# A change to a kernel

A Trainium2 kernel in raw Bass. Each change is traced through the code before it is run; then its result is given, and at the end why.

## The inputs

From the reference program:

~~~python
kernel_name = 'mk_xattn_ffn_d1_seqx_r4_061e3f'
~~~

The reference program's inputs, by name, type and shape:

~~~text
x: float32 [16, 100, 512]
ctx_2048: float32 [16, 361, 512]
itok_BxS_0_1023: int32 [16, 100]
L0_xattn_W_kvc: float32 [512, 128]
L0_xattn_W_dq: float32 [512, 192]
L0_xattn_W_uq: float32 [192, 2048]
L0_xattn_W_qr: float32 [192, 1024]
L0_xattn_W_uk: float32 [128, 2048]
L0_xattn_W_kr: float32 [128, 64]
L0_xattn_W_uv: float32 [128, 2048]
L0_xattn_W_o: float32 [2048, 512]
L0_ffn_gate_w: float32 [1408, 512]
L0_ffn_up_w: float32 [1408, 512]
L0_ffn_down_w: float32 [512, 1408]
L0_ffn_gate_s: float32 [1408]
L0_ffn_up_s: float32 [1408]
L0_ffn_down_s: float32 [512]
~~~

## The kernel

This version passes the check below. Parts that the changes do not touch are left out, as marked.

~~~python
from contextlib import ExitStack
import numpy as np
import concourse.bass as bass
from concourse import mybir
F32 = mybir.dt.float32
F32R = mybir.dt.float32r
I32 = mybir.dt.int32
BF16 = mybir.dt.bfloat16
ALU = mybir.AluOpType
ACT = mybir.ActivationFunctionType
AX = mybir.AxisListType
P = 128
NB, LQ, LK, D = 16, 100, 361, 512
H, HD, R = 16, 128, 64
KVC, QC = 128, 192
LOOKBACK = 8
WIN = LOOKBACK + 1
NEG = -1e30
# ... lines 19 to 21 left out
KC = D // P
TOK = NB * LQ
GQ = 14
GR = GQ * WIN
GROUPS = 3
GSTART = (0, 13, 26)
STEP = 40
STEPS = 8
TB = STEP * STEPS
BLOCKS = TOK // TB
BG = STEPS * GROUPS
ALLG = BLOCKS * BG
PERIOD = 5
HH = H // 2
SR = GQ * HH
LT = 80
NLT = TB // LT
ROW = KVC + R
KT = 3
TROWS = KT * P
# ... lines 42 to 53 left out
def build(nc, a):
    with ExitStack() as whole:
        def sb(name, shape, dt=F32, stack=whole):
            return stack.enter_context(nc.sbuf_tensor(name, shape, dt))
        def sem(name):
            return whole.enter_context(nc.semaphore(name))
        table = nc.dram_tensor("kv_table", [NB * TROWS, ROW], F32, kind="Internal").ap()
        x1 = nc.dram_tensor("x1_rows", [TOK, D], F32, kind="Internal").ap()
        ps = whole.enter_context(nc.psum_tensor("ps", [P, 8, 512], F32))
        ident = sb("ident", [P, P])
        rows = sb("rows", [LT, NLT, D])
        with ExitStack() as plain:
            rowsT32 = sb("rowsT32", [P, KC, TB], F32, plain)
            four32 = sb("four32", [P, KC, TB], F32, plain)
        rowsT = sb("rowsT", [P, KC, TB], F32R)
        four = sb("four", [P, KC, TB], F32R)
        ln_q = NormStage("lnq", sb, sem, rows, rowsT32, None, ps, ident)
        ln_f = NormStage("lnf", sb, sem, rows, rowsT, four, ps, ident)
        sums = [sb(f"residual{i}", [LT, D]) for i in range(2)]
        scale = sb("ffn_scale", [P, 2 * IC + KC])
# ... lines 74 to 80 stand in the diff
            for name, shape, dt in (("h_hi", [P, IC, TB], F32R), ("h_lo", [P, IC, TB], F32R),
                                    ("silu", [P, 2, TB], F32), ("hidden", [P, 2, TB], F32),
                                    ("yT", [P, KC, TB], F32), ("hi_back", [P, IC - FRONT, WR], F32R)):
                ffn[name] = sb(name, shape, dt, places)
                width += shape[1] * shape[2]
            sb("ffn_gap", [P, 2 * H * D - width], F32, places)
            with ExitStack() as plain:
                ffn["raw"] = sb("ffn_raw", [P, IC, WR], F32, plain)
            ffn["lo"] = sb("ffn_lo", [P, IC, WR], F32R, places)
# ... lines 90 to 92 left out
        for name, shape, dt in (
            ("wvo_hi", [P, H, D], F32R), ("wvo_lo", [P, H, D], F32R),
            ("wl_hi", [P, H, P], F32R), ("wl_lo", [P, H, P], F32R), ("wl_2", [P, H, P], F32R),
            ("wr_hi", [P, H, R], F32R), ("wr_lo", [P, H, R], F32R), ("wr_2", [P, H, R], F32R),
            ("wdq", [P, KC, 2 * P], F32),
            ("mask", [SR, GR], F32), ("other", [P, SR], BF16), ("blocks", [P, GROUPS * GR], BF16),
            ("cosq", [GR, PERIOD * GROUPS, R // 2], F32),
            ("sinq", [GR, PERIOD * GROUPS, R], F32), ("idx_all", [GR, ALLG], I32),
# ... lines 101 to 120 stand in the diff
        def sem(name):
            return ctx.enter_context(nc.semaphore(name))
        RAWS = 4
        UQ, UK, UV, QR, WO = 0, 2 * P, 3 * P, 4 * P, 5 * P
        HW = WO + D
# ... lines 126 to 132 stand in the diff
            base = sb("row_base", [GR, ALLG], F32, index)
            joff = sb("joff", [GR, 1], F32, index)
            segf = sb("segf", [GR, ALLG], F32, index)
            key = sb("key", [GR, ALLG], F32, index)
            empty = sb("empty", [GR, ALLG], F32, index)
# ... lines 138 to 150 stand in the diff
        cosk = sb("cosk", [P, KT, R // 2])
        sink = sb("sink", [P, KT, R])
        wkv_raw = four[:, :, 0:ROW]
        wkvcT = four[:, :, ROW:ROW + P]
# ... lines 155 to 162 stand in the diff
        pad, sums, mean, ctx_hi, ctx_lo = (sem(s) for s in ("pad", "sums", "mean", "ctx_hi", "ctx_lo"))
        mm, part_ev, tab_sum, rope_c, rope_s, tab_done = (
            sem(s) for s in ("mm", "part_ev", "tab_sum", "rope_c", "rope_s", "tab_done"))
        tab_out = [sem(f"tab_out{i}") for i in range(2)]
# ... lines 167 to 177 stand in the diff
            @block.sync
            def _(sp):
                def load_ctx(n, i):
                    sp.dma_start(raw[i][:, :, 0:LK], a["ctxT"][bass.ds(n, 1), :, :, :].rearrange("o p c k -> (o p) c k")
                                 ).then_inc(ctx_in[i], 16)
                def load_head(n, i):
                    sp.dma_start(hw[i][:, :], a["head_w"][bass.ds(n, 1), :, :].rearrange("o p c -> (o p) c")
# ... lines 185 to 201 stand in the diff
                        n = 4 * q + i + 2
                        sp.wait_ge(v_mm, n - 1)
                        sp.wait_ge(r_lo, 2 * n - 2)
                        load_head(n, i % 2)
                        sp.wait_ge(mm, n - 1)
                        load_ctx(n + 2, i)
                for n in (H - 2, H - 1):
# ... lines 209 to 229 stand in the diff
                                           cosk[:, :, :], ALU.mult).then_inc(rope_c, 1)
                        pool.tensor_tensor(rs[:, :, 32 * hf:32 * hf + 32],
                                           t[:, :, KVC + 32 - 32 * hf:KVC + 64 - 32 * hf],
                                           sink[:, :, 32 * hf:32 * hf + 32], ALU.mult).then_inc(rope_s, 1)
                    pool.wait_ge(rope_c, 2 * n + 2)
                    pool.wait_ge(rope_s, 2 * n + 2)
                    pool.tensor_tensor(t[:, :, KVC:ROW], rc[:, :, :], rs[:, :, :], ALU.add).then_inc(tab_done, 1)
# ... lines 237 to 258 stand in the diff
                        act.wait_ge(mm, n - 1)
                    for c in range(KC):
                        act.activation(hi[i % 2][:, c, 0:LK], raw[i][:, c, 0:LK], ACT.Copy,
                                       accum_out=ksum[i % 2][:, c:c + 1]).then_inc(sums, 1)
                    act.wait_ge(sums, KC * (n + 1))
                    act.activation(raw[i][:, :, LK:LK + 1], ksum[i % 2][:, :].rearrange("p (c o) -> p c o", o=1),
                                   ACT.Copy, scale=1.0 / LK).then_inc(mean, 1)
# ... lines 266 to 328 stand in the diff
                def low_weights(n, q, i):
                    dve.wait_ge(part_ev, n + 1)
                    if not isinstance(n, int) or n >= 2:
                        dve.wait_ge(tab_out[i % 2], 16 * (2 * q + i // 2))
                    b = 3 * (i % 2)
                    dve.tensor_tensor(tab[i % 2][:, :, :], ps[:, b:b + 3, 0:ROW], part[i % 2][:, :, :],
                                      ALU.add).then_inc(tab_sum, 1)
# ... lines 336 to 368 stand in the diff
                for c in range(KC):
                    last = pe.matmul(ps[:, 7, c * R:(c + 1) * R], wkvcT[:, c, :], wkr[:, :],
# ... lines 371 to 379 stand in the diff
                    def high(t, c):
                        return pe.matmul(ps[:, b + t, 0:2 * ROW], hi[i % 2][:, c, t * P:(t + 1) * P],
                                         wkv[:, c, :], start=(c == 0), stop=(c == KC - 1),
                                         skip_group_check=True)
# ... lines 384 to 389 stand in the diff
                            pe.matmul(ps[:, b + t, 0:ROW], lo[i][:, c, t * P:(t + 1) * P],
                                      wkv[:, c, 0:ROW], start=False, stop=False, skip_group_check=True)
                        last = high(t, KC - 1)
                    last.then_inc(mm, 1)
                    hd = hw[i % 2]
                    pe.wait_ge(hw_in[i % 2], 16 * (2 * q + i // 2 + 1))
                    if later or n >= 1:
# ... lines 397 to 412 stand in the diff
        self.st = sb(f"{tag}_st", [LT, NLT, 6])
        self.mv = sb(f"{tag}_mv", [LT, NLT, 2])
        self.var = sb(f"{tag}_var", [LT, NLT])
        self.rstd = sb(f"{tag}_rstd", [LT, NLT])
        self.power = sb(f"{tag}_power", [LT, NLT])
        self.stats_ok, self.power_ok, self.aggr_ok, self.var_ok, self.rstd_ok, self.norm_ok, self.turned, \
            self.hi_ok, self.lo_ok = (
                sem(f"{tag}_{s}") for s in ("stats", "power", "aggr", "var", "rstd", "norm", "turned", "hi", "lo"))
        self.read = self.hi_ok if t_lo is None else self.lo_ok
        self.c4, self.c1 = Count(NLT), Count(1)
    def stats(self, dve, b, t):
        dve.bn_stats(self.st[:, t, :], self.rows[:, t, :]).then_inc(self.stats_ok, 1)
    def variance(self, dve, b):
        dve.wait_ge(self.stats_ok, self.c4(b, NLT))
# ... lines 427 to 429 left out
        dve.wait_ge(self.aggr_ok, self.c4(b, NLT))
        dve.tensor_scalar(self.var[:, :], self.mv[:, :, 1], EPS, None, ALU.add).then_inc(self.var_ok, 1)
    def root(self, pool, b):
        pool.wait_ge(self.power_ok, self.c1(b, 1))
        pool.wait_ge(self.var_ok, self.c1(b, 1))
        pool.tensor_tensor(self.rstd[:, :], self.var[:, :], self.power[:, :], ALU.pow).then_inc(self.rstd_ok, 1)
    def normalise(self, dve, b, t):
        dve.wait_ge(self.rstd_ok, self.c1(b, 1))
        dve.tensor_scalar(self.rows[:, t, :], self.rows[:, t, :], self.mv[:, t, 0:1],
                          self.rstd[:, t:t + 1], ALU.subtract, ALU.mult).then_inc(self.norm_ok, 1)
    def turn(self, pe, b, t, banks):
        pe.wait_ge(self.norm_ok, self.c4(b, t + 1))
        if t >= 2:
            pe.wait_ge(self.read, self.c4(b, t - 1))
        for c in range(KC):
            last = pe.transpose(self.ps[:, banks[t % 2], c * LT:(c + 1) * LT],
                                self.rows[:, t, c * P:(c + 1) * P], self.ident[0:LT, 0:LT])
        last.then_inc(self.turned, 1)
    def _bank(self, t, banks):
        return self.ps[:, banks[t % 2], 0:KC * LT].rearrange("p (c t) -> p c t", c=KC)
    def high(self, act, b, t, banks):
        act.wait_ge(self.turned, self.c4(b, t + 1))
        act.activation(self.t_hi[:, :, t * LT:(t + 1) * LT], self._bank(t, banks), ACT.Copy).then_inc(self.hi_ok, 1)
    def low(self, dve, b, t, banks):
        dve.wait_ge(self.hi_ok, self.c4(b, t + 1))
# ... lines 455 to 457 left out
    def piece(self, dve, b, n, x_in, loads=1):
# ... lines 459 to 474 left out
class Residual:
    def __init__(self, tag, sem, rows, src, dst):
        self.src, self.dst, self.rows = src, dst, rows
        self.loaded = [sem(f"{tag}_in{i}") for i in range(2)]
        self.summed = sem(f"{tag}_sum")
        self.stored = [sem(f"{tag}_out{i}") for i in range(2)]
    def _tile(self, ap, b, t):
        return ap[bass.ds(b * TB + t * LT, LT), :]
    def load(self, sp, b, t, fresh=False):
# ... lines 484 to 486 left out
        sp.dma_start(self.rows[i][:, :], self._tile(self.src, b, t)).then_inc(self.loaded[i], 16)
    def store(self, sp, b, t):
        sp.wait_ge(self.summed, Count(NLT)(b, t + 1))
        sp.dma_start(self._tile(self.dst, b, t), self.rows[t % 2][:, :]).then_inc(self.stored[t % 2], 16)
    def start(self, sp, b, fresh=False):
# ... lines 492 to 499 left out
                self.load(sp, b, t + 3)
    def add(self, dve, b, t, done, bank):
        i = t % 2
        dve.wait_ge(self.loaded[i], b * 32 + 16 * (t // 2) + 16)
        dve.wait_ge(done, Count(NLT)(b, t + 1))
        dve.tensor_tensor(self.rows[i][:, :], bank, self.rows[i][:, :], ALU.add).then_inc(self.summed, 1)
# ... lines 506 to 512 stand in the diff
        return ctx.enter_context(nc.semaphore(name))
    E = 2 * GROUPS
    qc_hi, qc_lo, q2_hi, q2_lo = (four[:, i, :] for i in range(4))
    kvg = sb("gathered", [GR, SLOTS, GROUPS, ROW])
    ktn = [sb(f"key_latT{i}", [P, GROUPS * GR]) for i in range(2)]
    ktr = [sb(f"key_ropeT{i}", [P, 2, GROUPS * GR]) for i in range(2)]
# ... lines 519 to 531 left out
    ctx.enter_context(nc.sbuf_tensor("shared_space", [P, 2 * E * GR + 4 * GROUPS * SR + 16], F32))
# ... lines 533 to 538 left out
    ex = [sb(f"score_exp{i}", [SR, E, WIN]) for i in range(2)]
    tot = sb("exp_sum", [SR, E])
    inv = sb("exp_inv", [SR, E])
    pn = sb("prob", [SR, E, WIN])
    zeros = sem("zeros")
    res = Residual("res", sem, sums, a["x"], x1)
# ... lines 545 to 552 stand in the diff
        sem(s) for s in ("t_mm", "t_ev", "s_mm", "s_red", "s_scl", "s_max", "s_sub", "s_exp",
                         "s_sum", "s_inv", "s_pn", "pf_ok"))
    p_mm, p_ev, av_mm, lat_ev = (sem(s) for s in ("p_mm", "p_ev", "av_mm", "lat_ev"))
    oh_ok, ol_ok, o_mm, oT_act, oT_dve, bt_mm = (
        sem(s) for s in ("oh_ok", "ol_ok", "o_mm", "oT_act", "oT_dve", "bt_mm"))
    c1, c2, c4, c8, c16, c12, c24 = (Count(n) for n in (1, 2, NLT, STEPS, 16, 12, 24))
# ... lines 559 to 582 left out
    def split_high(act, c):
        act.wait_ge(ffn_in[c], 16)
        act.activation(ffn_high(ffn, c), ffn["raw"][:, c, :], ACT.Copy).then_inc(whi_ok, 1)
    def split_low(dve, c):
        dve.wait_ge(whi_ok, c + 1)
        dve.tensor_tensor(ffn["lo"][:, c, :], ffn["raw"][:, c, :], ffn_high(ffn, c).bitcast(F32),
                          ALU.subtract).then_inc(wlo_ok, 1)
    @block.sync
    def _(sp):
        def body(b, first, last):
            sp.wait_ge(ln.turned, c4(b, NLT))
            if not last:
                sp.dma_start(rows[:, :, :], a["x"][bass.ds((b + 1) * TB, TB), :]
                             .rearrange("(t p) d -> p t d", p=LT)).then_inc(x_in, 16)
# ... lines 597 to 647 left out
            pool.tensor_copy(idx[:, :], w["idx_all"][:, bass.ds(b * BG, BG)]).then_inc(idx_ok, 1)
# ... lines 649 to 665 left out
    def _(pe):
# ... lines 667 to 709 left out
        def turn_probs(b, s):
# ... lines 711 to 713 left out
            for g in range(GROUPS):
                for e in range(2):
                    at = (g % 2) * 2 * SR + e * SR
# ... lines 717 to 719 left out
        def values(b, s):
# ... lines 721 to 723 left out
            for g in range(GROUPS):
                at = (g % 2) * 2 * SR
# ... lines 726 to 728 left out
        def body(b, first, last_block):
            pe.wait_ge(qc_lo_ok, c2(b, 2))
# ... lines 731 to 734 left out
            for o in range(4, len(q_out)):
                if o >= 20 and not first:
                    pe.wait_ge(res.summed, c4(b - 1, o - 19))
                if o == 22:
                    pe.wait_ge(q_act, c12(b, 10))
                    pe.wait_ge(q_dve, c12(b, 10))
                    turn_keys(b, 0)
                query(b, o)
            pe.wait_ge(q_act, c12(b, 11))
            pe.wait_ge(q_dve, c12(b, 11))
            turn_keys(b, 1)
            pe.wait_ge(q_act, c12(b, 12))
            pe.wait_ge(q_dve, c12(b, 12))
# ... lines 748 to 750 left out
            for s in range(STEPS):
# ... lines 752 to 757 left out
                if s + 4 < STEPS:
                    turn_keys(b, s + 4)
                for t in tiles_at(s):
                    if last_block:
                        ln_f.turn(pe, 0, t, (2, 3))
                    else:
# ... lines 764 to 773 stand in the diff
                    cols = slice(m * P, (m + 1) * P)
                    parts = (("wvo_hi", o_hi), ("wvo_hi", o_lo), ("wvo_lo", o_hi))
                    for n, (wt, xs) in enumerate(parts):
                        last = pe.matmul(ps[:, 4 + m, 0:TB], w[wt][:, h, cols], xs[h % 2][:, :],
                                         start=(h == 0 and n == 0), stop=(h == H - 1 and n == 2))
                last.then_inc(o_mm, 1)
        blocks_of(pe, body)
    @block.scalar
    def _(act):
        def split_compressed(b):
            for m, dst in enumerate((qc_hi, q2_hi)):
                act.wait_ge(qc_mm, c2(b, m + 1))
                act.activation(dst[:, :], ps[:, m, 0:TB], ACT.Copy).then_inc(qc_hi_ok, 1)
        def take_keys(b, s):
# ... lines 788 to 792 left out
            act.activation(ktr[s % 2][R:P, 1, :], ps[0:R, key_bank(s) + 1, 0:GROUPS * GR], ACT.Copy).then_inc(t_ev, 1)
# ... lines 794 to 796 left out
        def take_probs(b, s):
            act.wait_ge(p_mm, c8(b, s + 1))
            act.activation(pt[s % 2][:, 0:4 * SR], ps[0:GR, 4, 0:4 * SR], ACT.Copy).then_inc(p_ev, 1)
            act.activation(pt[s % 2][:, 4 * SR:6 * SR], ps[0:GR, 5, 0:2 * SR], ACT.Copy).then_inc(p_ev, 1)
        def take_values(b, s):
            act.wait_ge(av_mm, c8(b, s + 1))
            for g in range(GROUPS):
                q0 = s * STEP + GSTART[g]
                at = (g % 2) * 2 * SR
                if g:
                    act.wait_ge(lat_ev, c24(b, 3 * s + g))
                act.activation(
                    q_lat[:, :, q0:q0 + GQ, :].rearrange("p e q i -> p e (q i)"),
                    ps[:, 6 + g // 2, at:at + 2 * SR].rearrange("p (e r) -> p e r", e=2),
                    ACT.Copy).then_inc(lat_ev, 1)
        def high_latent(b, h):
            if h >= 2:
# ... lines 814 to 821 stand in the diff
                act.wait_ge(q_mm, c24(b, o + 1))
                act.activation(q_dst(o), ps[:, q_bank(o), 0:TB], ACT.Copy).then_inc(q_act, 1)
            take_keys(b, 1)
            exps(b, 0)
            take_keys(b, 2)
            for s in range(STEPS):
# ... lines 828 to 848 left out
            for m in (0, 2):
                act.activation(oT[:, m, :], ps[:, 4 + m, 0:TB], ACT.Copy).then_inc(oT_act, 1)
        blocks_of(act, body)
    @block.vector
    def _(dve):
        def split_compressed(b):
            for m, (hi, lo) in enumerate(((qc_hi, qc_lo), (q2_hi, q2_lo))):
                dve.wait_ge(qc_hi_ok, c2(b, m + 1))
                dve.tensor_tensor(lo[:, :], ps[:, m, 0:TB], hi[:, :].bitcast(F32),
                                  ALU.subtract).then_inc(qc_lo_ok, 1)
        def window(b, s):
# ... lines 860 to 865 left out
            dve.scalar_tensor_tensor(
# ... lines 867 to 870 left out
                op0=ALU.mult, op1=ALU.add).then_inc(s_scl, 1)
# ... lines 872 to 874 left out
            dve.tensor_tensor(sd[s % 2][:, :, :], sa[:, :, :],
                              mx[:, :].unsqueeze(2).to_broadcast([SR, E, WIN]),
                              ALU.subtract).then_inc(s_sub, 1)
        def probs(b, s):
            dve.wait_ge(s_exp, c8(b, s + 1))
            dve.tensor_reduce(tot[:, :], ex[s % 2][:, :, :], AX.X, ALU.add).then_inc(s_sum, 1)
# ... lines 881 to 883 left out
            dve.tensor_tensor(pn[:, :, :], ex[s % 2][:, :, :],
                              inv[:, :].unsqueeze(2).to_broadcast([SR, E, WIN]),
                              ALU.mult).then_inc(s_pn, 1)
# ... lines 887 to 889 left out
            dve.tensor_tensor(
# ... lines 891 to 893 left out
                .to_broadcast([SR, E, GQ, WIN]), ALU.mult).then_inc(pf_ok, 1)
        def low_latent(b, h):
            dve.wait_ge(oh_ok, c16(b, h + 1))
            dve.tensor_tensor(o_lo[h % 2][:, :], q_lat[:, h % 2, :, h // 2], o_hi[h % 2][:, :].bitcast(F32),
                              ALU.subtract).then_inc(ol_ok, 1)
        adds, stats = (5, 7, 13, 17), (3, 9, 15, 21)
        def next_norm(b, last, piece):
            if last:
                ln_f.piece(dve, 0, piece, ffn_x_in)
# ... lines 903 to 910 stand in the diff
                if o in adds and not first:
                    add_back(dve, b - 1, adds.index(o))
                if o in stats:
                    next_norm(b, last, stats.index(o))
            window(b, 0)
            probs(b, 0)
# ... lines 917 to 935 left out
            for m in (1, 3):
                dve.tensor_copy(oT[:, m, :], ps[:, 4 + m, 0:TB]).then_inc(oT_dve, 1)
        blocks_of(dve, body)
    return res, turn_back, add_back, ffn_x_in, split_high, split_low, wlo_ok
def build_ffn(nc, block, ctx, a, ffn, ps, ident, x1, rows, rowsT, four, ln, sums, scale, attention,
              low_mass, low_any, low_flag):
    def sem(name):
        return ctx.enter_context(nc.semaphore(name))
    w_lo, h_hi, h_lo, act_g, hf, oT = (ffn[s] for s in ("lo", "h_hi", "h_lo", "silu", "hidden", "yT"))
    xT_hi, xT_lo = rowsT, four
    attn_res, attn_turn_back, attn_add_back, x_in, split_high, split_low, wlo_ok = attention
    s_in, tail_in, tail_out = sem("scale_in"), sem("tail_in"), sem("tail_out")
    mass_ok, any_step, any_mm, flag_ok = (sem(s) for s in ("mass_ok", "any_step", "any_mm", "flag_ok"))
    res = Residual("fres", sem, sums, x1, a["out"])
    g_mm, u_mm, silu_ok, hf_ok, hh_ok, hl_ok, d_mm, d_act, d_dve, y_mm = (
        sem(s) for s in ("g_mm", "u_mm", "silu_ok", "hf_ok", "hh_ok", "hl_ok", "d_mm", "d_act", "d_dve", "y_mm"))
# ... lines 952 to 1067 left out
    def _(act):
# ... lines 1069 to 1076 left out
        def high(b, c):
            act.wait_ge(hf_ok, cI(b, c + 1))
            act.activation(h_hi[:, c, :], hf[:, c % 2, :], ACT.Copy).then_inc(hh_ok, 1)
# ... lines 1080 to 1111 left out
    def _(dve):
# ... lines 1113 to 1117 left out
        def low(b, c):
# ... lines 1119 to 1170 left out
def constants():
    import numpy as np
    f = np.float32
    half = R // 2
# ... lines 1175 to 1178 left out
    first = np.array([s * STEP + g for s in range(TOK // STEP) for g in GSTART])
# ... lines 1180 to 1183 left out
    other = (query < GQ) & (query != (np.arange(SR) // HH)[None, :])
    blocks = (query < GQ) & (query == (np.arange(GR) // WIN)[None, :])
# ... lines 1186 to 1202 left out
    tok, first, arrays = constants()
# ... lines 1204 to 1233 left out
~~~

## The check

Each version is built for the chip and then run in the instruction-level simulator with its race detector on. The run must end, and the outputs must be finite and agree with the reference within bounds. A version can fail by a data race, a semaphore race, a deadlock, NaN or inf, wrong values, a read of memory that it has not written, or a refusal by the build. The simulator fills memory that was never written with NaN and refuses most reads of bytes that still belong to an earlier tile.

## Change 1, to the kernel above

~~~diff
--- before.py
+++ after.py
@@ -74,7 +74,7 @@
         low_mass = sb("low_mass", [P, IC])
         low_any = sb("low_any", [P, 1])
         low_flag = sb("low_flag", [1, 1], I32)
-        qc_mm = sem("qc_mm")
+        qc = [sem(name) for name in ("qc_mm", "qc_hi_ok", "qc_lo_ok")]
         ffn = {}
         with ExitStack() as places:
             width = 0
@@ -101,20 +101,20 @@
             ("neg_all", [SR, ALLG * WIN], F32),
         ):
             w[name] = sb(name, shape, dt)
-        build_setup(nc, a, w, ps, ident, table, rows, rowsT32, four32, ln_q, qc_mm)
+        build_setup(nc, a, w, ps, ident, table, rows, rowsT32, four32, four, ln_q, qc)
         with ExitStack() as ctx:
             with nc.Block() as block:
                 shared = build_attention(nc, block, ctx, a, w, ffn, ps, ident, table, x1, rows, rowsT32, four,
-                                         ln_q, ln_f, sums, qc_mm)
+                                         ln_q, ln_f, sums, qc)
                 build_ffn(nc, block, ctx, a, ffn, ps, ident, x1, rows, rowsT, four, ln_f, sums, scale, shared,
                           low_mass, low_any, low_flag)
-def compress(pe, b, m, w, rowsT, ps, ln, qc_mm):
+def compress(pe, b, m, bank, w, rowsT, ps, ln, qc_mm):
     pe.wait_ge(ln.hi_ok, Count(NLT)(b, NLT))
     for c in range(KC):
-        last = pe.matmul(ps[:, m, 0:TB], w["wdq"][:, c, m * P:(m + 1) * P], rowsT[:, c, :],
+        last = pe.matmul(ps[:, bank, 0:TB], w["wdq"][:, c, m * P:(m + 1) * P], rowsT[:, c, :],
                          start=(c == 0), stop=(c == KC - 1))
     last.then_inc(qc_mm, 1)
-def build_setup(nc, a, w, ps, ident, table, rows, rowsT, four, ln, qc_mm):
+def build_setup(nc, a, w, ps, ident, table, rows, rowsT, four, four_r, ln, qc):
     with ExitStack() as ctx:
         def sb(name, shape, dt=F32, stack=ctx):
             return stack.enter_context(nc.sbuf_tensor(name, shape, dt))
@@ -126,7 +126,7 @@
         with ExitStack() as plain:
             raw = [sb(f"ctx_raw{i}", [P, KC, TROWS], F32, plain) for i in range(RAWS)]
         lo = [sb(f"ctx_lo{i}", [P, KC, TROWS], F32R) for i in range(RAWS)]
-        hi = [sb("ctx_hi0", [P, KC, TROWS], F32R)]
+        hi = [sb(f"ctx_hi{i}", [P, KC, TROWS], F32R) for i in range(2)]
         ksum = [sb(f"ctx_sum{i}", [P, KC]) for i in range(2)]
         with ExitStack() as index:
             segp = sb("segp", [GR, ALLG], I32, index)
@@ -138,13 +138,12 @@
             over = sb("over", [GR, ALLG], F32, index)
             other32 = sb("other32", [P, SR], F32, index)
             blocks32 = sb("blocks32", [P, GR], F32, index)
-        hi.append(sb("ctx_hi1", [P, KC, TROWS], F32R))
+        keyh = sb("keyh", [SR, ALLG, WIN])
         part = [sb(f"tab_part{i}", [P, KT, ROW]) for i in range(2)]
         tab = [sb(f"tab{i}", [P, KT, ROW]) for i in range(2)]
         segh = sb("segh", [SR, ALLG], I32)
         seghf = sb("seghf", [SR, ALLG])
         joff9 = sb("joff9", [SR, WIN])
-        keyh = sb("keyh", [SR, ALLG, WIN])
         zero = sb("zero", [P, KC, TROWS - LK - 1])
         rc = sb("rope_cos", [P, KT, R])
         rs = sb("rope_sin", [P, KT, R])
@@ -155,8 +154,9 @@
         wkr = sb("wkr", [P, R])
         wkv = sb("wkv", [P, KC, 2 * ROW], F32R)
         hw = [sb(f"head_w{i}", [P, HW]) for i in range(2)]
-        w_in, kr_in, seg_in, rk_in, const_in, mask_in = (
-            sem(s) for s in ("w_in", "kr_in", "seg_in", "rk_in", "const_in", "mask_in"))
+        w_in, kr_in, seg_in, rk_in, const_in, mask_in, ident_in, wdq_in = (
+            sem(s) for s in ("w_in", "kr_in", "seg_in", "rk_in", "const_in", "mask_in", "ident_in", "wdq_in"))
+        qc_mm, qc_hi_ok, qc_lo_ok = qc
         ctx_in = [sem(f"ctx_in{i}") for i in range(RAWS)]
         hw_in = [sem(f"head_in{i}") for i in range(2)]
         fold, fold_ev, wkv_hi, wkv_lo = (sem(s) for s in ("fold", "fold_ev", "wkv_hi", "wkv_lo"))
@@ -167,11 +167,11 @@
         l_mm, l_hi, l_lo, v_mm, v_hi, v_lo, r_hi, r_lo = (
             sem(s) for s in ("l_mm", "l_hi", "l_lo", "v_mm", "v_hi", "v_lo", "r_hi", "r_lo"))
         chain, x_in = sem("index_chain"), sem("first_rows_in")
-        index_ok, done_mark = sem("index_ok"), sb("done_mark", [1, 1])
-        def turns(eng, turn, first=0):
-            for n in range(4):
-                turn(n, 0, n)
-            with eng.Fori(1, NB // 4) as q:
+        LN_BANK = 6
+        def turns(eng, turn):
+            for n in range(8):
+                turn(n, n // 4, n % 4)
+            with eng.Fori(2, NB // 4) as q:
                 for i in range(4):
                     turn(4 * q + i, q, i)
         with nc.Block() as block:
@@ -185,17 +185,17 @@
                                  ).then_inc(hw_in[i], 16)
                 sp.dma_start(wkvcT, a["wkvcT"].rearrange("p (c k) -> p c k", c=KC)).then_inc(kr_in, 16)
                 sp.dma_start(wkr[:, :], a["wkr"]).then_inc(kr_in, 16)
+                load_ctx(0, 0)
                 sp.dma_start(wkv_raw[:, :, 0:KVC], a["wkvc"]).then_inc(w_in, 16)
-                load_ctx(0, 0)
+                load_head(0, 0)
+                load_ctx(1, 1)
                 for dst, name in ((segp, "segp"), (segh, "segh"), (base, "row_base"), (joff, "joff"), (joff9, "joff9")):
                     sp.dma_start(dst[:, :], a[name]).then_inc(seg_in, 16)
+                sp.dma_start(rows[:, :, :], a["x"][0:TB, :].rearrange("(t p) d -> p t d", p=LT)).then_inc(x_in, 16)
+                load_head(1, 1)
+                load_ctx(2, 2)
                 sp.dma_start(other32[:, :], a["other"]).then_inc(mask_in, 16)
                 sp.dma_start(blocks32[:, :], a["blocks"]).then_inc(mask_in, 16)
-                load_ctx(1, 1)
-                load_head(0, 0)
-                sp.dma_start(rows[:, :, :], a["x"][0:TB, :].rearrange("(t p) d -> p t d", p=LT)).then_inc(x_in, 16)
-                load_ctx(2, 2)
-                load_head(1, 1)
                 load_ctx(3, 3)
                 with sp.Fori(0, NB // 4 - 1) as q:
                     for i in range(4):
@@ -209,21 +209,18 @@
                     sp.wait_ge(v_mm, n - 1)
                     sp.wait_ge(r_lo, 2 * n - 2)
                     load_head(n, n % 2)
-                sp.wait_ge(const_in, 80)
+                sp.wait_ge(const_in, 48)
             @block.gpsimd
             def _(pool):
                 pool.memset(zero[:, :, :], 0.0).then_inc(pad, 1)
                 pool.dma_start(cosk[:, :, :], a["cosk"]).then_inc(rk_in, 16)
                 pool.dma_start(sink[:, :, :], a["sink"]).then_inc(rk_in, 16)
-                pool.dma_start(ident[:, :], a["ident"]).then_inc(const_in, 16)
-                pool.dma_start(w["mask"][:, :], a["mask"]).then_inc(const_in, 16)
-                pool.dma_start(w["cosq"][:, :, :], a["cosq"]).then_inc(const_in, 16)
-                pool.dma_start(w["sinq"][:, :, :], a["sinq"]).then_inc(const_in, 16)
-                pool.dma_start(w["wdq"][:, :, :], a["wdq"]).then_inc(const_in, 16)
-                pool.wait_ge(rk_in, 32)
+                pool.dma_start(ident[:, :], a["ident"]).then_inc(ident_in, 16)
                 table_rows = table.rearrange("(b t p) c -> b p t c", t=KT, p=P)
                 def rope(n, q, i):
                     t = tab[i % 2]
+                    if isinstance(n, int) and n == 0:
+                        pool.wait_ge(rk_in, 32)
                     pool.wait_ge(tab_sum, n + 1)
                     for hf in range(2):
                         pool.tensor_tensor(rc[:, :, 32 * hf:32 * hf + 32], t[:, :, KVC + 32 * hf:KVC + 32 * hf + 32],
@@ -237,22 +234,80 @@
                     pool.wait_ge(tab_done, n + 1)
                     pool.dma_start(table_rows[bass.ds(n, 1), :, :, :].rearrange("o p t c -> (o p) t c"),
                                    t[:, :, :]).then_inc(tab_out[i % 2], 16)
+                def rope_weights(n, q, i):
+                    def at(name, rows=slice(0, P)):
+                        return w[name][rows, bass.ds(n, 1), :].rearrange("p o c -> p (o c)")
+                    low = slice(R, P)
+                    pool.wait_ge(hw_in[i % 2], 16 * (2 * q + i // 2 + 1))
+                    pool.tensor_copy(at("wr_hi"), hw[i % 2][:, QR:QR + R]).then_inc(r_hi, 1)
+                    pool.tensor_copy(at("wr_2"), hw[i % 2][:, QR + R:QR + 2 * R]).then_inc(r_hi, 1)
+                    pool.wait_ge(r_hi, 2 * n + 2)
+                    pool.tensor_tensor(at("wr_lo"), hw[i % 2][:, QR:QR + R], at("wr_hi").bitcast(F32),
+                                       ALU.subtract).then_inc(r_lo, 1)
+                    pool.wait_ge(r_lo, 2 * n + 1)
+                    pool.tensor_tensor(at("wr_2", low), hw[i % 2][low, QR + R:QR + 2 * R],
+                                       at("wr_2", low).bitcast(F32), ALU.subtract).then_inc(r_lo, 1)
+                    pool.wait_ge(r_lo, 2 * n + 2)
+                done = [0]
+                def link(ins):
+                    done[0] += 1
+                    ins.then_inc(chain, 1)
+                    pool.wait_ge(chain, done[0])
+                def index_work():
+                    pool.wait_ge(seg_in, 80)
+                    link(pool.tensor_copy(segf[:, :], segp[:, :]))
+                    link(pool.tensor_scalar(key[:, :], segf[:, :], joff[:, 0:1], 0.0, ALU.add, ALU.max))
+                    link(pool.tensor_scalar(key[:, :], key[:, :], float(LK - 1), None, ALU.min))
+                    link(pool.tensor_scalar(empty[:, :], segf[:, :], 0.0, None, ALU.is_lt))
+                    link(pool.tensor_scalar(over[:, :], segf[:, :], float(LK - 1 + LOOKBACK), None, ALU.is_gt))
+                    link(pool.tensor_tensor(empty[:, :], empty[:, :], over[:, :], ALU.add))
+                    link(pool.tensor_scalar(over[:, :], key[:, :], -1.0, float(LK), ALU.mult, ALU.add))
+                    link(pool.tensor_tensor(over[:, :], over[:, :], empty[:, :], ALU.mult))
+                    link(pool.tensor_tensor(key[:, :], key[:, :], over[:, :], ALU.add))
+                    link(pool.tensor_tensor(key[:, :], key[:, :], base[:, :], ALU.add))
+                    link(pool.tensor_copy(w["idx_all"][:, :], key[:, :]))
+                def mask_work():
+                    pool.wait_ge(mask_in, 32)
+                    link(pool.tensor_copy(w["other"][:, :], other32[:, :]))
+                    link(pool.tensor_copy(w["blocks"][:, :].rearrange("p (g k) -> p g k", g=GROUPS),
+                                          blocks32[:, :].unsqueeze(1).to_broadcast([P, GROUPS, GR])))
+                def key_mask_work():
+                    neg = w["neg_all"][:, :].rearrange("p (g j) -> p g j", j=WIN)
+                    link(pool.tensor_copy(seghf[:, :], segh[:, :]))
+                    link(pool.tensor_tensor(keyh[:, :, :], seghf[:, :].unsqueeze(2).to_broadcast([SR, ALLG, WIN]),
+                                            joff9[:, :].unsqueeze(1).to_broadcast([SR, ALLG, WIN]), ALU.add))
+                    link(pool.tensor_scalar(neg, keyh[:, :, :], 0.0, float(LK - 1), ALU.max, ALU.min))
+                    link(pool.tensor_tensor(neg, neg, keyh[:, :, :], ALU.subtract))
+                    link(pool.tensor_tensor(neg, neg, neg, ALU.mult))
+                    link(pool.tensor_scalar(neg, neg, 0.0, NEG, ALU.is_gt, ALU.mult))
+                def turn(n, q, i):
                     if isinstance(n, int) and n == 0:
-                        ln.root(pool, 0)
-                turns(pool, rope)
+                        index_work()
+                    rope_weights(n, q, i)
+                    if not isinstance(n, int) or n >= 1:
+                        rope(n - 1, q, i - 1)
+                    if isinstance(n, int):
+                        if n == 1:
+                            pool.dma_start(w["wdq"][:, :, :], a["wdq"]).then_inc(wdq_in, 16)
+                        if n == 2:
+                            ln.root(pool, 0)
+                            mask_work()
+                        if n == 3:
+                            pool.dma_start(w["mask"][:, :], a["mask"]).then_inc(const_in, 16)
+                            pool.dma_start(w["cosq"][:, :, :], a["cosq"]).then_inc(const_in, 16)
+                        if n == 5:
+                            pool.dma_start(w["sinq"][:, :, :], a["sinq"]).then_inc(const_in, 16)
+                        if n == 6:
+                            key_mask_work()
+                turns(pool, turn)
+                rope(NB - 1, 0, NB - 1)
                 for i in range(2):
                     pool.wait_ge(tab_out[i], 16 * (NB // 2))
             @block.scalar
             def _(act):
                 act.wait_ge(pad, 1)
-                for half in (*lo, hi[0]):
+                for half in (*lo, *hi):
                     act.activation(half[:, :, LK + 1:TROWS], zero[:, :, :], ACT.Copy)
-                act.wait_ge(fold, 1)
-                act.activation(wkv_raw[:, :, KVC:ROW], ps[:, 7, 0:KC * R].rearrange("p (c r) -> p c r", c=KC),
-                               ACT.Copy).then_inc(fold_ev, 1)
-                act.wait_ge(fold_ev, 1)
-                act.wait_ge(w_in, 16)
-                act.activation(wkv[:, :, 0:ROW], wkv_raw[:, :, :], ACT.Copy).then_inc(wkv_hi, 1)
                 def high_context(n, q, i):
                     act.wait_ge(ctx_in[i], 16 * (q + 1))
                     if not isinstance(n, int) or n >= 2:
@@ -266,63 +321,38 @@
                     act.wait_ge(mean, n + 1)
                     act.activation(hi[i % 2][:, :, LK:LK + 1], raw[i][:, :, LK:LK + 1], ACT.Copy).then_inc(ctx_hi, 1)
                 def high_weights(n, i):
-                    act.wait_ge(mm, n + 1)
+                    act.wait_ge(l_mm, n + 1)
                     b = 3 * (i % 2)
-                    act.activation(part[i % 2][:, :, :], ps[:, b:b + 3, ROW:2 * ROW], ACT.Copy).then_inc(part_ev, 1)
-                    act.wait_ge(l_mm, n + 1)
                     for k, name in enumerate(("wl_hi", "wl_2")):
                         act.activation(w[name][:, bass.ds(n, 1), :].rearrange("p o c -> p (o c)"),
-                                       ps[:, 6, k * P:(k + 1) * P], ACT.Copy).then_inc(l_hi, 1)
+                                       ps[:, b + k, 2 * ROW:2 * ROW + P], ACT.Copy).then_inc(l_hi, 1)
+                    act.activation(part[i % 2][:, :, :], ps[:, b:b + 3, ROW:2 * ROW], ACT.Copy).then_inc(part_ev, 1)
                     act.wait_ge(v_mm, n + 1)
                     act.activation(w["wvo_hi"][:, bass.ds(n, 1), :].rearrange("p o c -> p (o c)"), ps[:, 7, :],
                                    ACT.Copy).then_inc(v_hi, 1)
-                    for k, name in enumerate(("wr_hi", "wr_2")):
-                        act.activation(w[name][:, bass.ds(n, 1), :].rearrange("p o c -> p (o c)"),
-                                       hw[i % 2][:, QR + k * R:QR + (k + 1) * R], ACT.Copy).then_inc(r_hi, 1)
+                def first_high(m):
+                    act.wait_ge(qc_mm, m + 1)
+                    act.activation(four_r[:, 2 * m, :], ps[:, LN_BANK, 0:TB], ACT.Copy).then_inc(qc_hi_ok, 1)
                 def turn(n, q, i):
-                    if isinstance(n, int) and n == 1:
-                        act.wait_ge(index_ok, 1)
-                        act.activation(hi[1][:, :, LK + 1:TROWS], zero[:, :, :], ACT.Copy)
                     high_context(n, q, i)
+                    if isinstance(n, int) and n in (4, 5):
+                        ln.high(act, 0, 2 * (n - 4), (LN_BANK, LN_BANK))
                     if not isinstance(n, int) or n >= 1:
                         high_weights(n - 1, i - 1)
+                    if isinstance(n, int) and n in (4, 5):
+                        ln.high(act, 0, 2 * (n - 4) + 1, (LN_BANK, LN_BANK))
+                    if isinstance(n, int) and n in (6, 7):
+                        first_high(n - 6)
                 turns(act, turn)
                 high_weights(NB - 1, NB - 1)
-                for t in range(NLT):
-                    ln.high(act, 0, t, (0, 1))
             @block.vector
             def _(dve):
-                done = [0]
-                def link(ins):
-                    done[0] += 1
-                    ins.then_inc(chain, 1)
-                    dve.wait_ge(chain, done[0])
-                def key_mask_work():
-                    neg = w["neg_all"][:, :].rearrange("p (g j) -> p g j", j=WIN)
-                    link(dve.tensor_copy(seghf[:, :], segh[:, :]))
-                    link(dve.tensor_tensor(keyh[:, :, :], seghf[:, :].unsqueeze(2).to_broadcast([SR, ALLG, WIN]),
-                                           joff9[:, :].unsqueeze(1).to_broadcast([SR, ALLG, WIN]), ALU.add))
-                    link(dve.tensor_scalar(neg, keyh[:, :, :], 0.0, float(LK - 1), ALU.max, ALU.min))
-                    link(dve.tensor_tensor(neg, neg, keyh[:, :, :], ALU.not_equal))
-                    link(dve.tensor_scalar(neg, neg, NEG, None, ALU.mult))
-                def index_work():
-                    dve.wait_ge(seg_in, 80)
-                    link(dve.tensor_copy(segf[:, :], segp[:, :]))
-                    link(dve.tensor_scalar(key[:, :], segf[:, :], joff[:, 0:1], 0.0, ALU.add, ALU.max))
-                    link(dve.tensor_scalar(key[:, :], key[:, :], float(LK - 1), None, ALU.min))
-                    link(dve.tensor_scalar(empty[:, :], segf[:, :], 0.0, None, ALU.is_lt))
-                    link(dve.tensor_scalar(over[:, :], segf[:, :], float(LK - 1 + LOOKBACK), None, ALU.is_gt))
-                    link(dve.tensor_tensor(empty[:, :], empty[:, :], over[:, :], ALU.add))
-                    link(dve.tensor_scalar(over[:, :], key[:, :], -1.0, float(LK), ALU.mult, ALU.add))
-                    link(dve.tensor_tensor(over[:, :], over[:, :], empty[:, :], ALU.mult))
-                    link(dve.tensor_tensor(key[:, :], key[:, :], over[:, :], ALU.add))
-                    link(dve.tensor_tensor(key[:, :], key[:, :], base[:, :], ALU.add))
-                    link(dve.tensor_copy(w["idx_all"][:, :], key[:, :]))
-                    dve.wait_ge(mask_in, 32)
-                    link(dve.tensor_copy(w["other"][:, :], other32[:, :]))
-                    link(dve.tensor_copy(w["blocks"][:, :].rearrange("p (g k) -> p g k", g=GROUPS),
-                                         blocks32[:, :].unsqueeze(1).to_broadcast([P, GROUPS, GR])))
-                    dve.memset(done_mark[:, :], 0.0).then_inc(index_ok, 1)
+                dve.wait_ge(fold, 1)
+                dve.tensor_copy(wkv_raw[:, :, KVC:ROW],
+                                ps[:, 7, 0:KC * R].rearrange("p (c r) -> p c r", c=KC)).then_inc(fold_ev, 1)
+                dve.wait_ge(fold_ev, 1)
+                dve.wait_ge(w_in, 16)
+                dve.tensor_copy(wkv[:, :, 0:ROW], wkv_raw[:, :, :]).then_inc(wkv_hi, 1)
                 dve.wait_ge(wkv_hi, 1)
                 dve.tensor_tensor(wkv[:, :, ROW:2 * ROW], wkv_raw[:, :, :], wkv[:, :, 0:ROW].bitcast(F32),
                                   ALU.subtract).then_inc(wkv_lo, 1)
@@ -336,33 +366,31 @@
                     def at(name, rows=slice(0, P)):
                         return w[name][rows, bass.ds(n, 1), :].rearrange("p o c -> p (o c)")
                     dve.wait_ge(l_hi, 2 * n + 2)
-                    dve.tensor_tensor(at("wl_lo"), ps[:, 6, 0:P], at("wl_hi").bitcast(F32),
+                    dve.tensor_tensor(at("wl_lo"), ps[:, b, 2 * ROW:2 * ROW + P], at("wl_hi").bitcast(F32),
                                       ALU.subtract).then_inc(l_lo, 1)
                     low = slice(R, P)
-                    dve.tensor_tensor(at("wl_2", low), ps[low, 6, P:2 * P], at("wl_2", low).bitcast(F32),
+                    dve.tensor_tensor(at("wl_2", low), ps[low, b + 1, 2 * ROW:2 * ROW + P], at("wl_2", low).bitcast(F32),
                                       ALU.subtract).then_inc(l_lo, 1)
                     dve.wait_ge(v_hi, n + 1)
                     dve.tensor_tensor(at("wvo_lo"), ps[:, 7, :], at("wvo_hi").bitcast(F32),
                                       ALU.subtract).then_inc(v_lo, 1)
-                    dve.wait_ge(r_hi, 2 * n + 2)
-                    dve.tensor_tensor(at("wr_lo"), hw[i % 2][:, QR:QR + R], at("wr_hi").bitcast(F32),
-                                      ALU.subtract).then_inc(r_lo, 1)
-                    dve.tensor_tensor(at("wr_2", low), hw[i % 2][low, QR + R:QR + 2 * R],
-                                      at("wr_2", low).bitcast(F32), ALU.subtract).then_inc(r_lo, 1)
+                def first_low(m):
+                    dve.wait_ge(qc_hi_ok, m + 1)
+                    dve.tensor_tensor(four_r[:, 2 * m + 1, :], ps[:, LN_BANK, 0:TB], four_r[:, 2 * m, :].bitcast(F32),
+                                      ALU.subtract).then_inc(qc_lo_ok, 1)
                 def turn(n, q, i):
                     dve.wait_ge(ctx_hi, n + 1)
                     dve.tensor_tensor(lo[i][:, :, 0:LK + 1], raw[i][:, :, 0:LK + 1], hi[i % 2][:, :, 0:LK + 1].bitcast(F32),
                                       ALU.subtract).then_inc(ctx_lo, 1)
                     if not isinstance(n, int) or n >= 1:
                         low_weights(n - 1, q, i - 1)
-                    if isinstance(n, int) and n == 0:
-                        index_work()
                     if isinstance(n, int):
-                        for piece in ((0, 1, 2, 3), (4,), (5,), (6,))[n]:
+                        for piece in {1: (0, 1, 2, 3, 4), 3: (5, 6)}.get(n, ()):
                             ln.piece(dve, 0, piece, x_in)
+                        if n in (6, 7):
+                            first_low(n - 6)
                 turns(dve, turn)
                 low_weights(NB - 1, 0, NB - 1)
-                key_mask_work()
             @block.tensor
             def _(pe):
                 pe.wait_ge(kr_in, 32)
@@ -371,9 +399,23 @@
                                      start=True, stop=True)
                 last.then_inc(fold, 1)
                 pe.wait_ge(wkv_lo, 1)
+                def turn_rows(t):
+                    if t:
+                        pe.wait_ge(ln.hi_ok, t)
+                    ln.turn(pe, 0, t, (LN_BANK, LN_BANK))
                 def turn(n, q, i):
                     later = not isinstance(n, int)
                     b = 3 * (i % 2)
+                    if not later and n == 4:
+                        pe.wait_ge(ident_in, 16)
+                    if not later and n in (4, 5):
+                        turn_rows(2 * (n - 4))
+                    if not later and n in (6, 7):
+                        if n == 6:
+                            pe.wait_ge(wdq_in, 16)
+                        else:
+                            pe.wait_ge(qc_lo_ok, 1)
+                        compress(pe, 0, n - 6, LN_BANK, w, rowsT, ps, ln, qc_mm)
                     pe.wait_ge(ctx_hi, n + 1)
                     if later or n >= 2:
                         pe.wait_ge(tab_sum, n - 1)
@@ -384,6 +426,8 @@
                     for t in range(KT):
                         for c in range(KC - 1):
                             high(t, c)
+                    if not later and n in (4, 5):
+                        turn_rows(2 * (n - 4) + 1)
                     pe.wait_ge(ctx_lo, n + 1)
                     for t in range(KT):
                         for c in range(KC):
@@ -397,16 +441,11 @@
                         pe.wait_ge(l_lo, 2 * n)
                         pe.wait_ge(v_lo, 1 * n)
                     for k in range(2):
-                        last = pe.matmul(ps[:, 6, k * P:(k + 1) * P], hd[:, UQ + k * P:UQ + (k + 1) * P],
+                        last = pe.matmul(ps[:, b + k, 2 * ROW:2 * ROW + P], hd[:, UQ + k * P:UQ + (k + 1) * P],
                                          hd[:, UK:UK + P], start=True, stop=True)
                     last.then_inc(l_mm, 1)
                     pe.matmul(ps[:, 7, :], hd[:, UV:UV + P], hd[:, WO:HW], start=True, stop=True).then_inc(v_mm, 1)
                 turns(pe, turn)
-                pe.wait_ge(tab_sum, NB - 1)
-                for t in range(NLT):
-                    ln.turn(pe, 0, t, (0, 1))
-                for m in range(2):
-                    compress(pe, 0, m, w, rowsT, ps, ln, qc_mm)
 class NormStage:
     def __init__(self, tag, sb, sem, rows, t_hi, t_lo, ps, ident):
         self.rows, self.t_hi, self.t_lo, self.ps, self.ident = rows, t_hi, t_lo, ps, ident
@@ -506,7 +545,7 @@
     def finish(self, sp):
         for s in self.stored:
             sp.wait_ge(s, 32 * BLOCKS)
-def build_attention(nc, block, ctx, a, w, ffn, ps, ident, table, x1, rows, rowsT, four, ln, ln_f, sums, qc_mm):
+def build_attention(nc, block, ctx, a, w, ffn, ps, ident, table, x1, rows, rowsT, four, ln, ln_f, sums, qc):
     def sb(name, shape, dt=F32, stack=ctx):
         return stack.enter_context(nc.sbuf_tensor(name, shape, dt))
     def sem(name):
@@ -545,8 +584,8 @@
     x_in, ffn_x_in, tick = sem("x_in"), sem("x1_in"), sem("waited_tick")
     ffn_in = [sem(f"ffn_in{c}") for c in range(IC)]
     whi_ok, wlo_ok = sem("ffn_hi_ok"), sem("ffn_lo_ok")
-    qc_hi_ok, qc_lo_ok, q_mm, q_act, q_dve = (
-        sem(s) for s in ("qc_hi_ok", "qc_lo_ok", "q_mm", "q_act", "q_dve"))
+    qc_mm, qc_hi_ok, qc_lo_ok = qc
+    q_mm, q_act, q_dve = (sem(s) for s in ("q_mm", "q_act", "q_dve"))
     idx_ok, rot_cs, rot_ok = (sem(s) for s in ("idx_ok", "rot_cos_sin", "rot_ok"))
     gath = [sem(f"gathered{i}") for i in range(SLOTS)]
     t_mm, t_ev, s_mm, s_red, s_scl, s_max, s_sub, s_exp, s_sum, s_inv, s_pn, pf_ok = (
@@ -764,10 +803,10 @@
                         ln.turn(pe, b + 1, t, (2, 3))
                 if s == STEPS - 1 and not last_block:
                     pe.wait_ge(s_red, c16(b, 16))
-                    compress(pe, b + 1, 0, w, rowsT, ps, ln, qc_mm)
+                    compress(pe, b + 1, 0, 0, w, rowsT, ps, ln, qc_mm)
                 values(b, s)
             if not last_block:
-                compress(pe, b + 1, 1, w, rowsT, ps, ln, qc_mm)
+                compress(pe, b + 1, 1, 1, w, rowsT, ps, ln, qc_mm)
             for h in range(H):
                 pe.wait_ge(ol_ok, c16(b, h + 1))
                 for m in range(KC):
@@ -814,8 +853,6 @@
                 act.wait_ge(o_mm, c16(b, h - 1))
             act.activation(o_hi[h % 2][:, :], q_lat[:, h % 2, :, h // 2], ACT.Copy).then_inc(oh_ok, 1)
         def body(b, first, last):
-            if first:
-                split_compressed(b)
             for o in range(0, len(q_out), 2):
                 if o == 22:
                     take_keys(b, 0)
@@ -903,8 +940,6 @@
             else:
                 ln.piece(dve, b + 1, piece, x_in, loads=b + 1)
         def body(b, first, last):
-            if first:
-                split_compressed(b)
             for o in range(1, len(q_out), 2):
                 dve.wait_ge(q_mm, c24(b, o + 1))
                 dve.tensor_copy(q_dst(o), ps[:, q_bank(o), 0:TB]).then_inc(q_dve, 1)
~~~

### Trace

1. The hunks in order:
   - `qc_mm` becomes the list `qc` of three semaphores.
   - Setup also receives `four_r`, and `compress` takes a `bank`.
   - `hi[1]` moves ahead of the `index` stack and `keyh` moves behind it. `index_ok` and `done_mark` go.
   - New semaphores are `ident_in` and `wdq_in`; `LN_BANK = 6`. Eight turns are unrolled, then `Fori(2, 4)`.
   - SP loads are reordered, and the `const_in` wait falls from 80 to 48.
   - Pool takes over the index, mask and key-mask work and the `wr_*` splits, and runs `rope` one turn late.
   - ACT drops the fold, `wkv` and `wr` work, moves `ln.high` into its turns, and gains `first_high`. DVE takes the fold and `wkv` copies, and gains `first_low`.
   - PE moves the `wl` products from bank 6 to columns 384:512 of banks b and b+1. It also runs the first transposes and `compress` in bank 6.
   - Attention's `split_compressed(b)` on the first block goes.

2. Memory. `ALLG` is 5*24 = 120. `keyh` takes 120*9*4 = 4320 bytes per partition and each `hi` takes 4*384*4 = 6144. Before, `hi[1]` covered the index area (3836 bytes before padding) and `keyh` stood apart. Now `keyh` covers that area and `hi[1]` stands apart. The sum 6144+4320 is unchanged.

3. Could `keyh` overwrite live index tensors? Every user of them is now Pool: `index_work` at n=0, `mask_work` at n=2, `key_mask_work` at n=6. Each `link` waits for its own increment of `chain`. The loads are covered by `seg_in` 80 (five DMAs) and `mask_in` 32 (two). `segh`, `seghf` and `joff9` lie outside. ACT can now pad both `hi` tiles at the start, since no index tensor shares their bytes.

4. Columns of the `wl` product: 2*ROW = 384 and 384+128 = 512, exactly the end of a 2 KiB bank. Its `start=True` clears the bank's written bits, as the Trainium skill's PSUM page states. The context group in that bank has already ended, because `last = high(t, KC - 1)` precedes these products on PE. Data is not cleared, so `part` and `tab` still read good sums.

5. Does PE write bank b while ACT or DVE reads it? ACT now waits `l_mm` n+1 before it reads `wl` and then `part`. DVE waits `part_ev` n+1, which follows ACT's two `wl` reads on its strict FIFO. So PE, ACT and DVE take the bank in turn.

6. Reuse of bank b at n+2. `tab_sum` n+1 alone would not cover DVE's later `wl_lo` read. PE at turn n+1 already waited `l_lo` 2*(n+1), which covers both subtractions of turn n. For n=0, turn 1 waits `l_lo` 2 and turn 2 writes bank 0. For n=13, turn 14 waits 28 and turn 15 writes bank 3. The gap seen in `tab_sum` is covered by the earlier wait.

7. Bank 6. Turn 4 on PE transposes row tile 0. ACT copies it (`hi_ok` 1), and `turn_rows(1)` waits `hi_ok` 1. Tiles 2 and 3 wait 2 and 3. `compress` m=0 at turn 6 waits `hi_ok` 4. ACT reads on `qc_mm` 1, DVE on `qc_hi_ok` 1, and PE writes m=1 after `qc_lo_ok` 1. ACT's second read needs `qc_mm` 2. No two engines meet there.

8. Is there a cycle at turn 4? PE's `turn_rows(0)` needs `norm_ok` 1 from DVE turn 3. DVE turn 3 needs `part_ev` 3 from ACT turn 3, which needs PE turn 2. `rstd_ok` comes from Pool turn 2 after `rope(1)`, which needs `tab_sum` 2 from DVE turn 2. ACT's `ln.high` of tile 1 stands after `high_weights(3)`, and PE sends that tile needing only `ctx_hi` 5, `tab_sum` 3 and `hi_ok` 1, all earlier. No cycle.

9. Pieces 4 and 5. The body of `piece` is left out. If piece 4 waited `rstd_ok`, DVE turn 1 would wait on Pool turn 2, which waits on DVE turn 2. The printed lines do not show that wait in piece 4. Seven pieces for four tiles fit four statistics, one variance and two normalising pairs, with the root at turn 2 and pieces 5 and 6 at turn 3. Some doubt remains.

10. Turn 7 on PE waits `qc_lo_ok` 1 from DVE turn 6. That needs ACT turn 6, whose `high_weights(5)` needs PE turn 5 and whose `qc_mm` 1 comes at the start of PE turn 6. This ends.

11. Indices with i-1 = -1. `tab[-1 % 2]` is `tab[1]`, right for n-1 = 3. `low_weights(3, 1, -1)` waits `tab_out[1]` 16*(2-1) = 16, the store of the table of context 1. `low_weights(4, 1, 0)` waits 32 on slot 0, the stores of the tables of contexts 0 and 2. The final call waits 16*7 = 112, seven odd stores.

12. The head buffer. SP waits `v_mm` n-1 and `r_lo` 2n-2 before loading head n. For head 2 that is `r_lo` 2: both Pool subtractions of head 0, issued after `r_hi` 2 was waited. Pool itself waits `hw_in`. It stores `r_lo` for head n before entering `rope(n-1)`, so SP is not held behind that table.

13. Operands on Pool. All are SBUF; nothing reads PSUM. `wr_2` starts at partition 64 for both inputs and output. The F32R outputs are new for Pool; the Trainium skill does not say how Pool rounds them. The replaced `not_equal` becomes difference, square, `> 0`, times `NEG`: integers differing by at least 1 give `NEG`, and equal ones give zero. Same values.

14. DVE now copies the fold from bank 7, waits `fold_ev` and `w_in`, then writes `wkv`. PE waits `wkv_lo` before bank 7 is written again. `const_in` counts `mask`, `cosq`, `sinq`: 48. `ident` and `wdq` have PE waits before first use.

15. Handover. `four_r` slots 0 and 2 get the highs, 1 and 3 the lows, matching `qc_hi, qc_lo, q2_hi, q2_lo`. `wkv_raw` and `wkvcT` share those bytes but were last read before `wkv_lo`, long before turn 6. Attention's PE waits `qc_lo_ok` `c2(0,2)`: 2, which setup supplied. Later blocks count on from it, and `compress` there still names banks 0 and 1.

16. Weighing: no printed line leaves an access unordered. The riskiest new access is the `wl` product beside the table sums in bank b, closed by `pe.wait_ge(l_lo, 2 * n)` one turn ahead of reuse. Remaining doubts are the unseen pieces and Pool's F32R writes. The forecast is that the version passes.

Verdict before the run: it passes the check (chance of passing: 80 in 100).

### Result

The version passed the check. It also gave the right result on a Trainium2 chip.

## Why change 1 passed

A near version failed with a data race:

~~~text
PsumBankConflict: PSUM bank conflict (core 0): DVE READ(ps) and the earlier Activation READ(ps) both use PSUM bank 0, partitions 0-31, and nothing orders them: the earlier instruction is Activation instruction #20 and engine DVE is only synchronized with Activation instructions through #19.
Prior Instruction I-571 : ACT Activation out=[dt.float32r@wl_hi_set:[[2048, 128], [1, 128]]] in=[dt.float32@ps_set+384:[[4096, 128], [1, 128]], 0, 1, 0] func=ActivationFunctionType.Copy  update:S[l_hi]++1
[cut]
~~~

From that version to this one:

~~~diff
--- before.py
+++ after.py
@@ -245,6 +245,8 @@
                     pool.tensor_tensor(at("wr_lo"), hw[i % 2][:, QR:QR + R], at("wr_hi").bitcast(F32),
                                        ALU.subtract).then_inc(r_lo, 1)
+                    pool.wait_ge(r_lo, 2 * n + 1)
                     pool.tensor_tensor(at("wr_2", low), hw[i % 2][low, QR + R:QR + 2 * R],
                                        at("wr_2", low).bitcast(F32), ALU.subtract).then_inc(r_lo, 1)
+                    pool.wait_ge(r_lo, 2 * n + 2)
                 done = [0]
                 def link(ins):
@@ -322,8 +324,8 @@
                     act.wait_ge(l_mm, n + 1)
                     b = 3 * (i % 2)
-                    act.activation(part[i % 2][:, :, :], ps[:, b:b + 3, ROW:2 * ROW], ACT.Copy).then_inc(part_ev, 1)
                     for k, name in enumerate(("wl_hi", "wl_2")):
                         act.activation(w[name][:, bass.ds(n, 1), :].rearrange("p o c -> p (o c)"),
                                        ps[:, b + k, 2 * ROW:2 * ROW + P], ACT.Copy).then_inc(l_hi, 1)
+                    act.activation(part[i % 2][:, :, :], ps[:, b:b + 3, ROW:2 * ROW], ACT.Copy).then_inc(part_ev, 1)
                     act.wait_ge(v_mm, n + 1)
                     act.activation(w["wvo_hi"][:, bass.ds(n, 1), :].rearrange("p o c -> p (o c)"), ps[:, 7, :],
~~~

The place most likely to break is bank b, which now holds both the table sums and the `wl` product in columns 384 to 511. ACT and DVE both read it. In `high_weights` the two copies that increment `l_hi` come first. The copy into `part[i % 2]`, which increments `part_ev`, comes after them. DVE's `low_weights` starts with `dve.wait_ge(part_ev, n + 1)`, so when it reads `ps[:, b:b + 3, 0:ROW]` all three ACT reads are over. Its `wl_lo` reads come later still.

The near version issued the `part` copy first. Its message names ACT instruction #20, the `wl_hi` copy from `ps_set+384` with `update:S[l_hi]++1`, and says DVE is synchronized only through #19, likely the `part` copy. The unordered DVE read is likely the table sum, released by `part_ev` while ACT was still reading bank 0. Different columns do not help.

The rule comes from the message and from the Trainium skill's PSUM page: two engines must not access one bank and quadrant at once, and two reads count. By that page the near order could also return wrong data on a chip (not run).

The trace in hindsight. The forecast was right. Step 5 covers the pair in the message: "DVE waits `part_ev` n+1, which follows ACT's two `wl` reads" is what the near version lacked for that pair. Step 16 ranked the PE reuse of the bank highest, closed by the `l_lo` wait of step 6, while the near failure lay between ACT and DVE.

Step 8 is false in "needing only `ctx_hi` 5, `tab_sum` 3 and `hi_ok` 1": `turn` for tile 1 also waits `norm_ok` 2. DVE's pieces 5 and 6 at turn 3 are likely what supplies it, so the conclusion holds.

Step 9 rested on the left-out body of `piece`; the pass settles that no deadlock arises there. Step 13 left open how Pool writes F32R; the simulator and the chip run both gave right results.

To carry over. When a product moves into a PSUM bank that two engines already read, check that what the second engine waits for covers the first engine's last read of that bank, whatever columns each one reads.
